# A change to a kernel

A Trainium2 kernel in raw Bass for eight cores. Each change is traced through the code before it is run; then its result is given, and at the end why.

## The inputs

From the reference program:

~~~python
kernel_name = 'mk_prb_d1_jaxref_1024_8d1682'
def setup_inputs(seed: int = 0):
    np.random.seed(seed)
    _w = jnp.asarray
    def _L0_attn_setup():
        import jax, jax.numpy as jnp
        import numpy as np
        HEADS = 16
        DIM_HEAD = 64
        SCALE = 8.0
        NUM_NULL_KV = 2
        NON_CAUSAL_PREFIX = 64
        LN_EPS = 1e-05
        def _l2norm(t):
            n = jnp.sqrt(jnp.sum(t * t, axis=-1, keepdims=True))
            return t / jnp.maximum(n, 1e-12)
        def _layer_norm(x, gamma):
            mu = jnp.mean(x, axis=-1, keepdims=True)
            var = jnp.mean((x - mu) ** 2, axis=-1, keepdims=True)
            return (x - mu) * jax.lax.rsqrt(var + LN_EPS) * gamma
        key = jax.random.key(seed)
        ks = jax.random.split(key, 6)
        b, n, dim = (2, 2048, 1024)
        inner = HEADS * DIM_HEAD
        return {'x': jax.random.normal(ks[0], (b, n, dim), jnp.float32), 'gamma': jnp.ones((dim,), jnp.float32), 'Wq': jax.random.normal(ks[1], (dim, inner), jnp.float32) * dim ** (-0.5), 'Wkv': jax.random.normal(ks[2], (dim, 2 * DIM_HEAD), jnp.float32) * dim ** (-0.5), 'q_scale': jnp.ones((DIM_HEAD,), jnp.float32), 'k_scale': jnp.ones((DIM_HEAD,), jnp.float32), 'null_kv': jax.random.normal(ks[3], (2, NUM_NULL_KV, DIM_HEAD), jnp.float32), 'Wout': jax.random.normal(ks[4], (inner, dim), jnp.float32) * inner ** (-0.5)}
    _L0_attn_in = _L0_attn_setup()
    def _L0_ffn_setup():
        import jax, jax.numpy as jnp
        import numpy as np
        EPS = 1e-05
        def _quantize(W):
            gamma = jnp.mean(jnp.abs(W))
            return jnp.clip(jnp.round(W / (gamma + EPS)), -1.0, 1.0)
        key = jax.random.key(seed)
        k_x, k_w1, k_b1, k_w2, k_b2 = jax.random.split(key, 5)
        n_embd = 1024
        d_ff = 4 * n_embd
        B, S = (4, 4096)
        bound1 = 1.0 / np.sqrt(n_embd)
        bound2 = 1.0 / np.sqrt(d_ff)
        x = jax.random.normal(k_x, (B, S, n_embd), dtype=jnp.float32)
        W1 = jax.random.uniform(k_w1, (d_ff, n_embd), jnp.float32, -bound1, bound1)
        b1 = jax.random.uniform(k_b1, (d_ff,), jnp.float32, -bound1, bound1)
        W2 = jax.random.uniform(k_w2, (n_embd, d_ff), jnp.float32, -bound2, bound2)
        b2 = jax.random.uniform(k_b2, (n_embd,), jnp.float32, -bound2, bound2)
        return {'x': x, 'W1': W1, 'b1': b1, 'W2': W2, 'b2': b2}
    _L0_ffn_in = _L0_ffn_setup()
    _d = {
        "L0_attn_x": _L0_attn_in["x"],
        "L0_attn_gamma": _L0_attn_in["gamma"],
        "L0_attn_Wq": _L0_attn_in["Wq"],
        "L0_attn_Wkv": _L0_attn_in["Wkv"],
        "L0_attn_q_scale": _L0_attn_in["q_scale"],
        "L0_attn_k_scale": _L0_attn_in["k_scale"],
        "L0_attn_null_kv": _L0_attn_in["null_kv"],
        "L0_attn_Wout": _L0_attn_in["Wout"],
        "L0_ffn_W1": _L0_ffn_in["W1"],
        "L0_ffn_b1": _L0_ffn_in["b1"],
        "L0_ffn_W2": _L0_ffn_in["W2"],
        "L0_ffn_b2": _L0_ffn_in["b2"],
    }
    _x0 = _d["L0_attn_x"]
    _d["L0_attn_x"] = jax.random.normal(jax.random.fold_in(jax.random.key(seed), 1), (8, 2048, 1024), dtype=_x0.dtype)
    del _x0
    return _d
~~~

## The kernel

This version passes the check below. Parts that the changes do not touch are left out, as marked.

~~~python
import contextlib
import numpy as np
import ml_dtypes
import concourse.bass as bass
import concourse.mybir as mybir
from concourse.bass_utils import run_bass_kernel_spmd
F32 = mybir.dt.float32
BF16 = mybir.dt.bfloat16
FP8 = mybir.dt.float8e4
F32R = mybir.dt.float32r
AF = mybir.ActivationFunctionType
ALU = mybir.AluOpType
# ... lines 13 to 16 left out
SCALE = 8.0
T, D, H, F, PRE = 2048, 1024, 16, 4096, 64
NT, ND, NF, NB, NP, BW = 16, 8, 32, 4, 8, 512
NJ = 128
def make_consts():
    t = np.arange(128)[None, :]
    kk = np.arange(128)[:, None]
    m0 = kk <= t
    m1 = m0 | ((t < PRE) & (kk < PRE))
    blk = np.zeros((128, 128), np.float32)
# ... lines 27 to 38 stand in the diff
MASKN = {}
for _s, (_b, _p, _c) in enumerate(STEPS):
# ... lines 41 to 44 left out
for _s, (_b, _p, _c) in enumerate(STEPS):
    AVS[_s + (3 if _c == 0 else 2)].append(_s)
for _l in AVS:
    _l.sort()
# ... lines 49 to 147 stand in the diff
for _u in range(NW):
    _l = 8 + _u * 48 // 10
    for _k in range(4):
        put(3, _l + _k, "w", _u, 2 * _k, 2 * _k + 2)
# ... lines 152 to 192 stand in the diff
    else:
# ... lines 194 to 242 stand in the diff
    W2r = dW2T.rearrange("(c p) d -> c p d", p=128)
    stack = contextlib.ExitStack()
    def sem(name):
        return stack.enter_context(nc.semaphore(name))
    def sb(name, shape, dtype):
        return stack.enter_context(nc.sbuf_tensor(name, shape, dtype))
    pst = contextlib.ExitStack()
    ps = pst.enter_context(nc.psum_tensor("ps", [128, 4, 512], F32))
    pav = pst.enter_context(nc.psum_tensor("pav", [128, 2, 512], F32))
# ... lines 252 to 256 left out
    QO = sb("QO", [128, ND, T], BF16)
    Wqb = sb("Wqb", [128, ND, D], BF16)
    stg = sb("stg", [128, 4, D], F32)
    atmp = sb("atmp", [128, D], BF16)
# ... lines 261 to 275 stand in the diff
    nks = sb("nks", [128, 2], F32)
    cmax = sb("cmax", [128, 1], F32)
    negC = sb("negC", [128, 1], F32)
    epsc = sb("epsc", [128, 1], F32)
    tiny = sb("tiny", [128, 1], F32)
    mv = sb("mv", [128, NB, 4, 2], F32)
    lnv = sb("lnv", [128, NB, 4], F32)
# ... lines 283 to 290 stand in the diff
    thr = sb("thr", [128, 2], F32)
# ... lines 292 to 310 stand in the diff
    r2 = contextlib.ExitStack()
    W1q = r2.enter_context(nc.sbuf_tensor("W1q", [128, ND, F], FP8))
    W2q = r2.enter_context(nc.sbuf_tensor("W2q", [128, NF, D], FP8))
    r3 = contextlib.ExitStack()
    attnT = r3.enter_context(nc.sbuf_tensor("attnT", [128, 6, 2, BW], BF16))
    khsT = r3.enter_context(nc.sbuf_tensor("khsT", [128, T], BF16))
    sq = r3.enter_context(nc.sbuf_tensor("sq", [128, 512], F32R))
    rs = r3.enter_context(nc.sbuf_tensor("rs", [128, 512], F32))
    qf = r3.enter_context(nc.sbuf_tensor("qf", [128, 2, 512], F32))
# ... lines 320 to 322 left out
    r3pad = r3.enter_context(nc.sbuf_tensor("r3pad", [128, 8, 1024], BF16))
    xw = r3.enter_context(nc.sbuf_tensor("xw", [128, 4, 512], F32))
# ... lines 325 to 337 stand in the diff
    s_s8r = sem("s_s8r")
    s_cmax = sem("s_cmax")
    s_negC = sem("s_negC")
    s_nksq = sem("s_nksq")
    s_nkmm = sem("s_nkmm")
# ... lines 343 to 352 stand in the diff
    s_wgp = sem("s_wgp")
# ... lines 354 to 359 stand in the diff
    s_mv = sem("s_mv")
    s_lnv = sem("s_lnv")
# ... lines 362 to 365 left out
    s_um = sem("s_um")
    s_sqa = sem("s_sqa")
    s_sqp = sem("s_sqp")
    s_qf = sem("s_qf")
    s_ss = sem("s_ss")
    s_uln = sem("s_uln")
    s_urs = sem("s_urs")
    s_khs = sem("s_khs")
# ... lines 374 to 381 stand in the diff
    s_avs = sem("s_avs")
    s_av = sem("s_av")
# ... lines 384 to 390 left out
    s_gmm = sem("s_gmm")
# ... lines 392 to 406 left out
    def bank(key):
        if key in WBANK:
            return pw[:, WBANK[key], :]
        if key[0] == "cm":
            return pav[:, 0, 256 * key[1]:256 * key[1] + 256]
        if key[0] == "v":
            return pav[:, 1, :]
        return ps[:, 2, :] if key[0] == "q" else ps[:, 3, :]
    def wait_mul(eng, key):
        if key[0] == "k":
            eng.wait_ge(s_khs, key[1] + 1)
        else:
            eng.wait_ge(s_qmul, NP * key[1] + key[2] + 1)
    def work_wait(pe, key):
# ... lines 421 to 438 stand in the diff
            pe.wait_ge(s_thr, 2)
    ACCB = [pav[:, 0, :], pav[:, 1, :], pw[:, 0, :], pw[:, 1, :]]
    def tensor(pe):
# ... lines 442 to 446 left out
                pe.wait_ge(s_xnT[k], 16 * b)
        def stage(s):
# ... lines 449 to 456 stand in the diff
                if g == 1:
                    pe.wait_ge(s_cen, 2)
                pe.wait_ge(s_od, 16)
                for c in range(ND):
                    if g == 0 and c < 4:
# ... lines 462 to 468 stand in the diff
                k = s[1]
                pe.wait_ge(s_id, 16)
                pe.wait_ge(s_xn, k + 1)
# ... lines 472 to 487 stand in the diff
                    work_wait(pe, s[:2])
                    pe.wait_ge(s_wkv, 2)
                    tokens_ready(B)
                for c in range(c0, c1):
                    mm = pe.matmul(bank(s[:2]), Wkk[:, c, :], xnT[:, c, B * BW:(B + 1) * BW],
# ... lines 493 to 521 left out
            elif kind == "ss":
# ... lines 523 to 525 left out
                if key in SQA:
                    pe.wait_ge(s_sqa, SQA[key] + 1)
                else:
                    pe.wait_ge(s_sqp, SQP[key] + 1)
                pe.matmul(bank(s), blkr[:], sq[:], start=True,
                          stop=True).then_inc(s_ss, 1)
# ... lines 532 to 539 stand in the diff
                if c0 == 0:
                    work_wait(pe, s[:2])
                    pe.wait_ge(s_wout, 16)
                    pe.wait_ge(s_oT[i % 4], 16 * (i // 4 + 1))
                for c in range(c0, c1):
                    mm = pe.matmul(bank(s[:2]), QO[:, c, i * 128:(i + 1) * 128], Wqb[:, c, hh * 512:hh * 512 + 512],
                                   start=(c == 0), stop=(c == ND - 1))
                if c1 == ND:
                    mm.then_inc(s_w, 1)
        def scores(st):
            b, p, c = STEPS[st]
            j0 = max(0, c - 4 * b) * 128
            if c == 0:
                pe.wait_ge(s_qmul, NP * b + p + 1)
# ... lines 554 to 561 stand in the diff
        def values(st):
            b, p, c = STEPS[st]
            pr = b * NP + p
            r = max(0, c - 4 * b)
            if c == 0:
                pe.wait_ge(s_v, b + 1)
# ... lines 568 to 575 stand in the diff
                    pe.wait_ge(s_mask, MASKN[st])
                for hh in range(2):
                    mm = pe.matmul(pav[:, hh, qt * 65:qt * 65 + 65],
                                   attnT[:, st % 6, hh, qt * 128:(qt + 1) * 128], vones[:, c, :],
# ... lines 580 to 594 stand in the diff
        for sl in range(NS + LAG):
            if sl < NS:
# ... lines 597 to 602 left out
        for g in range(NB):
            for fc in range(NF):
# ... lines 605 to 612 left out
                mm.then_inc(s_mm1, 1)
            for jj in range(4):
                for hh in range(2):
                    i = g * 4 + jj
# ... lines 617 to 623 stand in the diff
                        pe.wait_ge(s_y, n - 3)
                    if n >= NW:
                        pe.wait_ge(s_oT[jj], 16 * NB)
# ... lines 627 to 629 left out
                    for fc in range(NF):
# ... lines 631 to 634 left out
                        mm = pe.matmul(ACCB[n % 4], h_sb[:, fc, jj * 128:(jj + 1) * 128],
                                       W2q[:, fc, hh * 512:hh * 512 + 512], start=(fc == 0 and n < NW),
                                       stop=(fc == NF - 1))
                    mm.then_inc(s_acc, 1)
# ... lines 639 to 665 stand in the diff
            slot = u % 4
            ve.wait_ge(s_stg[slot], 16 * (u // 4 + 1))
# ... lines 668 to 696 left out
        def stage(s):
# ... lines 698 to 710 left out
            elif kind == "ln3":
# ... lines 712 to 727 left out
                ve.tensor_scalar(xnbf[:, k, :], xr_sb[:, k, :], rstd[:, B, k:k + 1], nmr[:, B, k:k + 1], ALU.mult,
                                 ALU.add).then_inc(s_xn, 1)
# ... lines 730 to 747 stand in the diff
                ve.tensor_copy(vones[:, 4 * B:4 * B + 4, 0:64],
# ... lines 749 to 763 stand in the diff
                                            ALU.mult, ALU.mult).then_inc(s_khs, 1)
                else:
                    b, p = key[1], key[2]
                    ve.tensor_tensor(QO[:, p, b * BW:(b + 1) * BW], src, rs[:],
                                     ALU.mult).then_inc(s_qmul, 1)
# ... lines 769 to 779 left out
                ve.tensor_scalar(thr[:], bank(("g2",))[:, 0:2], 0.5 / (F * D), 0.5 * Q_EPS, ALU.mult,
                                 ALU.add).then_inc(s_thr, 1)
                ve.tensor_scalar(nthr[:], bank(("g2",))[:, 0:2], -0.5 / (F * D), -0.5 * Q_EPS, ALU.mult,
                                 ALU.add).then_inc(s_thr, 1)
# ... lines 784 to 807 left out
        for n in range(2 * NT):
            i, hh = divmod(n, 2)
# ... lines 810 to 812 left out
            ve.tensor_tensor(stg[:, i % 4, hh * 512:hh * 512 + 512], ACCB[n % 4],
# ... lines 814 to 824 stand in the diff
            if kind == "ln2":
                B = s[1]
                if B == 0:
                    k = s[2]
                    ac.wait_ge(s_mv, k + 1)
                    ac.activation(lnv[:, 0, k:k + 1], mv[:, 0, k, 1:2], AF.Ln, bias=epsc[:, 0:1]).then_inc(s_lnv, 1)
# ... lines 831 to 837 left out
            elif kind == "nk":
# ... lines 839 to 841 left out
                ac.activation(nkr[:], nkl[:], AF.Exp, scale=-0.5).then_inc(s_nkr, 1)
            elif kind == "xt":
                k = s[1]
                ac.wait_ge(s_xt, k + 1)
                ac.activation(xnT[:, :, k * 128:(k + 1) * 128], psb[:, k, :].rearrange("p (c t) -> p c t", c=ND),
# ... lines 847 to 883 stand in the diff
            ac.activation(attnT[:, st % 6, :, j0:512], ps[:, 2 * (st % 2):2 * (st % 2) + 2, 0:512 - j0], AF.Exp,
                          bias=negC[:, 0:1]).then_inc(s_exp, 1)
        for s in PREL:
            stage(s)
        ac.wait_ge(s_negC, 1)
# ... lines 889 to 895 left out
        for g in range(NB):
            for fc in range(NF):
# ... lines 898 to 904 left out
                if g == 0 and fc == 24:
                    for j in range(4):
                        ac.wait_ge(s_oT[j], 16 * NB)
                if g > 0 and fc == 0:
# ... lines 909 to 918 stand in the diff
        gp.tensor_copy(Wvb[:], wkv32[:, :, 64:128]).then_inc(s_wkv, 1)
        def stage(s):
            kind = s[0]
# ... lines 922 to 954 stand in the diff
            if st in MASKN:
                b, p, c = STEPS[st]
                j0 = (c - 4 * b) * 128
# ... lines 958 to 963 left out
        gp.dma_start(out=b2_sb[:], in_=db2.broadcast_to([128, D])).then_inc(s_b2, 16)
        gp.wait_ge(s_b2, 16)
        for i in range(NT):
            gp.wait_ge(s_xf[i % 4], 16 * (i // 4 + 1))
            gp.tensor_tensor(stg[:, i % 4, :], stg[:, i % 4, :], b2_sb[:], ALU.add).then_inc(s_xb, 1)
# ... lines 969 to 978 stand in the diff
            nload[0] += 1
            if u >= NJ:
                return
            if u >= 4:
                sy.wait_ge(s_wfree, u - 3)
# ... lines 984 to 986 left out
        def stage(s):
# ... lines 988 to 997 left out
            elif kind == "xld":
                B = s[1]
# ... lines 1000 to 1021 left out
        for sl in range(NS + LAG):
            for s in SCHED[sl]:
                stage(s)
            for st in AVS[sl]:
                pr = pair_end(st)
# ... lines 1027 to 1033 stand in the diff
                        sy.dma_start_transpose(QO[:, :, i * 128:(i + 1) * 128], o_sb[:, k, :]).then_inc(s_oT[k], 16)
        for _ in range(NJ - NJA):
            load()
        sy.wait_ge(s_wfree, NJ)
# ... lines 1038 to 1076 left out
def kernel(L0_attn_x, L0_attn_gamma, L0_attn_Wq, L0_attn_Wkv, L0_attn_q_scale,
           L0_attn_k_scale, L0_attn_null_kv, L0_attn_Wout, L0_ffn_W1, L0_ffn_b1,
           L0_ffn_W2, L0_ffn_b2):
    def arr(a):
        return np.ascontiguousarray(a, dtype=np.float32)
    x = arr(np.asarray(L0_attn_x))
# ... lines 1083 to 1109 stand in the diff
~~~

## The check

Each version is built for the chip and then run in the instruction-level simulator with its race detector on. The run must end, and the outputs must be finite and agree with the reference within bounds. A version can fail by a data race, a semaphore race, a deadlock, NaN or inf, wrong values, a read of memory that it has not written, or a refusal by the build. The simulator fills memory that was never written with NaN and refuses most reads of bytes that still belong to an earlier tile.

## Change 1, to the kernel above

~~~diff
--- before.py
+++ after.py
@@ -27,12 +27,9 @@
     blk[0:64, 0:64] = 1.0
     blk[64:128, 64:128] = 1.0
     return {
-        "c_mask": np.stack([m0, m1], 1).astype(ml_dtypes.bfloat16),
-        "c_ones_d": np.full((128, 128), 1.0 / D, ml_dtypes.bfloat16),
-        "c_ones_f": np.ones((128, 128), np.float32),
-        "c_blk": blk,
         "c_ident": np.eye(128).astype(ml_dtypes.bfloat16),
-    }
+        "c_od_mask": np.concatenate([np.full((128, 128), 1.0 / D), m0, m1], 1).astype(ml_dtypes.bfloat16),
+    }, blk
 STEPS = [(b, p, c) for b in range(NB) for p in range(NP) for c in range(4 * b + 4)]
 NS = len(STEPS)
 FIRST = [STEPS.index((b, 0, 0)) for b in range(NB)] + [NS]
@@ -49,99 +46,87 @@
 def pair_end(st):
     b, p, c = STEPS[st]
     return b * NP + p if c == 4 * b + 3 else None
-NGROUP = [[(0, 2), (2, 4), (4, 6), (6, 8)], [(0, 2), (2, 4), (4, 6), (6, 8)], [(0, 2), (2, 4), (4, 8)], [(0, 8)]]
-NULLS = [(b, g) for b in range(NB) for g in range(len(NGROUP[b]))]
-NIDX = {key: n for n, key in enumerate(NULLS)}
-NCUM = [sum(len(NGROUP[a]) for a in range(b + 1)) for b in range(NB)]
-def null_of(b, p):
-    for g, (p0, p1) in enumerate(NGROUP[b]):
-        if p0 <= p < p1:
-            return NIDX[b, g]
 PREL = [("ln1", 0, 0), ("ln2", 0, 0), ("ln1", 0, 1), ("ln2", 0, 1), ("ln3", 0, 0), ("xt", 0), ("ln1", 0, 2),
         ("ln2", 0, 2), ("ln3", 0, 1), ("xt", 1), ("ln1", 0, 3), ("ln2", 0, 3), ("ln3", 0, 2), ("xt", 2),
-        ("ln3", 0, 3), ("wga", 0), ("wga", 1), ("wgp", 0, 2), ("wga", 2), ("xt", 3), ("wga", 3), ("wgp", 0, 3),
-        ("s8",), ("nk",), ("k", 0, 0, 8), ("cm", 0), ("sq", ("k", 0)), ("cen", 0), ("ss", ("k", 0)), ("rs", ("k", 0)),
-        ("mul", ("k", 0)), ("q", 0, 0, 0, 8), ("sq", ("q", 0, 0)), ("cen", 1), ("v", 0, 0), ("v", 0, 1),
-        ("ss", ("q", 0, 0)), ("rs", ("q", 0, 0)), ("mul", ("q", 0, 0)), ("nulls",),
-        ("q", 0, 1, 0, 4), ("wgp", 1, 0), ("wgp", 1, 1), ("wgp", 1, 2), ("wgp", 1, 3), ("xld", 1)]
+        ("s8",), ("nk",), ("ln3", 0, 3), ("xt", 3), ("wga", 0), ("wga", 1), ("wgp", 0, 2), ("wga", 2), ("wga", 3),
+        ("wgp", 0, 3), ("k", 0, 0, 8), ("sq", ("k", 0)), ("cm", 0), ("cen", 0), ("ss", ("k", 0)), ("ln", ("k", 0)),
+        ("ex", ("k", 0)), ("q", 0, 0, 0, 8), ("sq", ("q", 0, 0)), ("mul", ("k", 0)), ("v", 0, 0), ("v", 0, 1),
+        ("ss", ("q", 0, 0)), ("ln", ("q", 0, 0)), ("ex", ("q", 0, 0)), ("cen", 1), ("mul", ("q", 0, 0)),
+        ("v", 0, 2), ("v", 0, 3), ("q", 0, 1, 0, 8), ("nulls",), ("vev", 0), ("qf", ("q", 0, 1)),
+        ("sq", ("q", 0, 1))]
+PREL += [("wgp", g, j) for g in (1, 2, 3) for j in range(4)] + [("xld", 1)]
 SCHED = [[] for _ in range(NS + LAG)]
+SLOT = {s: -1 for s in PREL}
 def put(b, l, *stage):
     SCHED[FIRST[b] + l].append(stage)
+    SLOT[stage] = FIRST[b] + l
+EARLY = [("k", 0), ("k", 1), ("q", 1, 0)] + [("q", 0, p) for p in range(NP)]
+DIRECT = [("k", 0), ("q", 0, 0)]
 def put_chunk(b, l, key, parts):
     for k in range(parts):
         put(b, l + k, *key, k * 8 // parts, (k + 1) * 8 // parts)
     l += parts
-    if key[1] > 0:
-        put(b, l - 1, "qf", key)
-        l += 1
-    put(b, l - 1, "sq", key)
-    put(b, l, "ss", key)
-    put(b, l, "rs", key)
-    put(b, l + 1, "mul", key)
+    put(b, l, "qf", key)
+    if key in EARLY:
+        put(b, l, "sq", key)
+        put(b, l + 2, "ss", key)
+        put(b, l + 2, "ln", key)
+        put(b, l + 3, "ex", key)
+        put(b, l + 4, "mul", key)
+    else:
+        put(b, l + 1, "sq", key)
+        put(b, l + 3, "ss", key)
+        put(b, l + 4, "ln", key)
+        put(b, l + 5, "ex", key)
+        put(b, l + 6, "mul", key)
 def put_values(b, l, B):
     for k in range(4):
         put(b, l + k // 2, "v", B, k)
     put(b, l + 2, "vev", B)
-def put_null(b, l, B, g):
-    put(b, l, "null", B, g)
-    put(b, l + 1, "nexp", B, g)
 def put_ln(b, l, B, d):
     for k in range(4):
         put(b, l + d * k, "ln1", B, k)
     put(b, l + 4 * d, "ln2", B)
     for k in range(4):
         put(b, l + 4 * d + 1 + d * k, "ln3", B, k)
-put(0, 0, "q", 0, 1, 4, 8)
-put(0, 0, "sq", ("q", 0, 1))
-put(0, 0, "v", 0, 2)
-put(0, 0, "v", 0, 3)
-put(0, 0, "vev", 0)
-put(0, 0, "cm", 1)
-put(0, 0, "cen", 2)
-put(0, 1, "ss", ("q", 0, 1))
-put(0, 1, "rs", ("q", 0, 1))
+put(0, 0, "ss", ("q", 0, 1))
+put(0, 0, "ln", ("q", 0, 1))
+put(0, 1, "ex", ("q", 0, 1))
 put(0, 2, "mul", ("q", 0, 1))
-put(0, 2, "cen", 3)
-put_null(0, 3, 0, 0)
-for _g in (2, 3):
-    for _k in range(4):
-        put(0, 1 + 8 * (_g - 2) + _k, "wgp", _g, _k)
-    put(0, 5 + 8 * (_g - 2), "cm", _g)
-    put(0, 6 + 8 * (_g - 2), "cen", 2 * _g)
-    put(0, 8 + 8 * (_g - 2), "cen", 2 * _g + 1)
-for _p in range(2, NP):
-    put_chunk(0, 4 * _p - 6, ("q", 0, _p), 2)
-    if _p % 2 == 1:
-        put_null(0, 4 * _p - 2, 0, _p // 2)
-put_ln(0, 3, 1, 1)
-put(0, 13, "xld", 2)
-put_values(0, 21, 1)
-put_chunk(0, 24, ("k", 1), 2)
-put_chunk(0, 27, ("q", 1, 0), 2)
-put_chunk(1, 0, ("q", 1, 1), 2)
-put_null(1, 4, 1, 0)
-for _p in range(2, NP):
-    put_chunk(1, 6 * _p - 7, ("q", 1, _p), 4)
-    if _p % 2 == 1:
-        put_null(1, 6 * _p - 1, 1, _p // 2)
+for _g, _l in ((1, -1), (2, 2), (3, 6)):
+    if _g == 1:
+        PREL += [("cm", 1), ("cmc", 1), ("cen", 2)]
+        put(0, 1, "cen", 3)
+    else:
+        put(0, _l, "cm", _g)
+        put(0, _l + 1, "cmc", _g)
+        put(0, _l + 2, "cen", 2 * _g)
+        put(0, _l + 4, "cen", 2 * _g + 1)
+for _p, _l in zip(range(2, NP), (0, 4, 8, 11, 14, 18)):
+    put_chunk(0, _l, ("q", 0, _p), 2)
+put_ln(0, 5, 1, 1)
+put(0, 15, "xld", 2)
+put_chunk(0, 21, ("k", 1), 2)
+put_chunk(0, 24, ("q", 1, 0), 2)
+put_chunk(0, 28, ("q", 1, 1), 2)
+put_values(0, 30, 1)
 put_ln(1, 2, 2, 3)
 put(1, 28, "xld", 3)
-put_values(1, 41, 2)
-put_chunk(1, 44, ("k", 2), 4)
-put_chunk(1, 50, ("q", 2, 0), 4)
-put_chunk(1, 56, ("q", 2, 1), 4)
-put_null(2, 0, 2, 0)
+for _p in range(2, NP):
+    put_chunk(1, 6 * _p - 10, ("q", 1, _p), 4)
+put_chunk(1, 38, ("k", 2), 4)
+put_chunk(1, 44, ("q", 2, 0), 4)
+put_chunk(1, 50, ("q", 2, 1), 4)
+put_values(1, 55, 2)
 put_ln(2, 2, 3, 3)
-for _p in range(2, NP):
-    put_chunk(2, 6 * _p - 11, ("q", 2, _p), 4)
-put_null(2, 14, 2, 1)
-put_null(2, 38, 2, 2)
+put_chunk(1, 57, ("q", 2, 2), 4)
+for _p in range(3, NP):
+    put_chunk(2, 6 * _p - 18, ("q", 2, _p), 4)
 for _p in range(NP):
-    put_chunk(2, 37 + 6 * _p, ("q", 3, _p), 4)
-put(2, 85, "wold")
-put_chunk(2, 85, ("k", 3), 4)
-put_values(2, 91, 3)
-put_null(2, 94, 3, 0)
+    put_chunk(2, 30 + 6 * _p, ("q", 3, _p), 4)
+put(2, 77, "wold")
+put_chunk(2, 78, ("k", 3), 4)
+put_values(2, 86, 3)
 NW = 24
 for _u in range(4):
     put(3, 0, "wx", _u)
@@ -152,41 +137,42 @@
     put(3, _l + 4, "wadd", _u)
     put(3, _l + 5, "wst", _u)
     if _u + 4 < NW:
-        put(3, _l + 9, "wx", _u + 4)
+        put(3, _l + 14, "wx", _u + 4)
 def jobs(b, pairs, locs):
     for p in pairs:
         for l in locs:
             put(b, p * (4 * b + 4) + l, "job")
-jobs(0, range(3, NP), (2,))
-jobs(0, range(5, NP), (3,))
-jobs(1, range(NP), (2, 3, 4, 5))
-jobs(2, range(4), (2, 3, 4, 6, 7, 8))
-put(2, 48, "g1")
-put(2, 49, "g2")
-put(2, 50, "g3")
-jobs(2, range(4, NP), (3, 5, 7, 9))
-jobs(3, range(NP), (2, 4, 7, 10, 12))
+jobs(0, range(4, NP), (2,))
+jobs(1, range(6), (2, 3, 4, 5))
+jobs(1, range(6, NP), (2, 4, 5))
+jobs(2, range(6), (2, 4, 6, 7, 9))
+put(2, 68, "g1")
+put(2, 69, "g2")
+put(2, 71, "g3")
+jobs(2, range(6, NP), (2, 4, 6, 8, 10))
+jobs(3, range(NP), (2, 5, 8, 11))
 ORDER = list(PREL)
 for _s in range(NS + LAG):
     ORDER += SCHED[_s]
-POS = {s: i for i, s in enumerate(ORDER) if s[0] != "job"}
 NJA = sum(1 for s in ORDER if s[0] == "job")
 assert 96 <= NJA <= NJ
 UNITS = [s[1] for s in ORDER if s[0] == "ss"]
 UIDX = {key: n for n, key in enumerate(UNITS)}
 NU = len(UNITS)
-assert [s[1] for s in ORDER if s[0] == "sq"] == [s[1] for s in ORDER if s[0] == "rs"] == UNITS
-assert [s[1] for s in ORDER if s[0] == "mul"] == UNITS
+for _k in ("sq", "ln", "ex", "mul"):
+    assert [s[1] for s in ORDER if s[0] == _k] == UNITS
 assert [s[:-2] for s in ORDER if s[0] in ("k", "q") and s[-1] == 8] == UNITS
-SQP = {key: n for n, key in enumerate(k for k in UNITS if k[1] > 0)}
-SQA = {key: n for n, key in enumerate(k for k in UNITS if k[1] == 0)}
+COPIES = [s[1] for s in ORDER if s[0] == "qf"]
+QF = {key: n for n, key in enumerate(COPIES)}
+SQA = {key: n for n, key in enumerate(k for k in UNITS if k in EARLY)}
+SQP = {key: n for n, key in enumerate(k for k in UNITS if k not in EARLY)}
 WGP = {s[1:]: n for n, s in enumerate(s for s in ORDER if s[0] == "wgp")}
 OWNB = {("cm", 0), ("cm", 1), ("v", 0), ("q", 0, 0), ("ss", ("q", 0, 0))}
-RELEASE = {"null": "nexp", "g2": "g3", "w": "wadd", "v": "vev"}
 WBANK, WPREV = {}, {}
 _last = [None, None]
+_free = [-9, -9]
 for _s in ORDER:
-    if _s[0] in ("null", "g2", "cm", "ss"):
+    if _s[0] in ("g2", "cm", "ss"):
         _key = _s
     elif _s[0] in ("k", "q", "w", "v"):
         _key = _s[:3] if _s[0] == "q" else _s[:2]
@@ -194,49 +180,37 @@
         continue
     if _key in WBANK or _key in OWNB:
         continue
-    def _free(i):
-        k = _last[i]
-        if k is None:
-            return -1
-        if k[0] in ("k", "q"):
-            return POS["mul" if k in SQA else "qf", k]
-        if k[0] == "ss":
-            return POS["rs", k[1]]
-        if k[0] == "cm":
-            return POS["cen", 2 * k[1] + 1]
-        return POS[(RELEASE[k[0]],) + k[1:]]
-    _i = min((0, 1), key=_free)
-    assert _free(_i) < POS[_s], (_key, _last)
+    _i = 0 if _free[0] <= _free[1] else 1
+    assert _free[_i] <= SLOT[_s], (_key, _last)
     WBANK[_key], WPREV[_key] = _i, _last[_i]
     _last[_i] = _key
+    if _key[0] in ("k", "q"):
+        _free[_i] = SLOT["mul" if _key in DIRECT else "qf", _key]
+    elif _key[0] == "ss":
+        _free[_i] = SLOT["ln", _key[1]]
+    else:
+        _free[_i] = SLOT[({"cm": "cmc", "g2": "g3", "w": "wadd", "v": "vev"}[_key[0]],) + _key[1:]]
 def build_program():
     nc = bass.Bass("TRN2", target_bir_lowering=False)
     def din(name, shape):
         return nc.dram_tensor(name, shape, F32, kind="ExternalInput").ap()
     dx = din("x", [T, D])
-    dgamma = din("gamma", [128, ND])
-    dWq = din("Wq", [D, D])
-    dWkv = din("Wkv", [D, 128])
-    dqs2 = din("q_scale", [128, 1])
-    dks2 = din("k_scale", [128, 1])
-    dqsr = din("q_scale_row", [1, 64])
-    dksr = din("k_scale_row", [1, 64])
-    dnk = din("null_k", [128, 2])
-    dvn = din("null_v", [32, H, 65])
+    dWq = din("Wq", [4, 128, ND, 256])
+    dWkv = din("Wkv", [128, ND, 128])
+    dcfr = din("cfr", [128, 260])
+    dcfp = din("cfp", [128, 168])
+    dvn = din("null_v", [128, 4, 65])
     dWout = din("Wout", [D, D])
     dW1T = din("W1T", [D, F])
-    db1 = din("b1", [128, NF])
     dW2T = din("W2T", [F, D])
     db2 = din("b2", [1, D])
     dY = nc.dram_tensor("y", [T, D], F32, kind="ExternalOutput").ap()
     dcon = {}
-    for n, a in make_consts().items():
+    for n, a in make_consts()[0].items():
         dt = BF16 if a.dtype == ml_dtypes.bfloat16 else F32
         dcon[n] = nc.dram_tensor(n, list(a.shape), dt, kind="ExternalInput").ap()
     xr = dx.rearrange("(i p) d -> i p d", p=128)
     yr = dY.rearrange("(i p) d -> i p d", p=128)
-    Wqr = dWq.rearrange("(c p) e -> p c e", p=128)
-    Wkvr = dWkv.rearrange("(c p) e -> p c e", p=128)
     Woutr = dWout.rearrange("(c p) e -> p c e", p=128)
     ypr = nc.dram_tensor("ypart", [T, D], F32).ap().rearrange("(i p) d -> i p d", p=128)
     W1r = dW1T.rearrange("(c p) (q f) -> q c p f", p=128, q=4)
@@ -261,15 +235,14 @@
     Wkk = sb("Wkk", [128, ND, 128], BF16)
     Wvb = sb("Wvb", [128, ND, 64], BF16)
     blkr = sb("blkr", [128, 128], F32R)
-    mask = sb("mask", [128, 2, 128], BF16)
-    ones_d = sb("ones_d", [128, 128], BF16)
-    ones_f = sb("ones_f", [128, 128], F32)
-    b1_sb = sb("b1_sb", [128, NF], F32)
-    gam = sb("gam", [128, ND], F32)
-    qs2 = sb("qs2", [128, 1], F32)
-    ks2 = sb("ks2", [128, 1], F32)
+    od_mask = sb("od_mask", [128, 384], BF16)
+    ones_d = od_mask[:, 0:128]
+    mask = od_mask[:, 128:384].rearrange("p (m t) -> p m t", m=2)
+    cfp = sb("cfp", [128, 168], F32)
+    gam = cfp[:, 0:ND]
+    b1_sb = cfp[:, ND:ND + NF]
+    ones_f = cfp[:, 40:168]
     s8col = sb("s8col", [128, 1], F32)
-    nk = sb("nk", [128, 2], F32)
     nksq = sb("nksq", [128, 2], F32)
     nkl = sb("nkl", [128, 2], F32)
     nkr = sb("nkr", [128, 2], F32)
@@ -283,8 +256,8 @@
     rstd = sb("rstd", [128, NB, 4], F32)
     nmr = sb("nmr", [128, NB, 4], F32)
     bst = sb("bst", [128, 4, 2, 6], F32)
-    nexpT = sb("nexpT", [128, 2, BW], BF16)
-    nkst = sb("nkst", [128, 288], BF16)
+    cms = sb("cms", [128, 256], F32)
+    nkz = sb("nkz", [128, 640], BF16)
     rec = sb("rec", [128, 2, 4], F32)
     pabs = sb("pabs", [128, 64], F32)
     gcol = sb("gcol", [128, 2], F32)
@@ -292,19 +265,22 @@
     nthr = sb("nthr", [128, 2], F32)
     r1 = contextlib.ExitStack()
     vones = r1.enter_context(nc.sbuf_tensor("vones", [128, NT, 65], BF16))
-    vn = r1.enter_context(nc.sbuf_tensor("vn", [128, H, 65], BF16))
+    vn = r1.enter_context(nc.sbuf_tensor("vn", [128, 4, 65], BF16))
     r1.close()
     r1 = contextlib.ExitStack()
     b2_sb = r1.enter_context(nc.sbuf_tensor("b2_sb", [128, D], F32))
-    r1pad = r1.enter_context(nc.sbuf_tensor("r1pad", [128, 32], BF16))
     r2 = contextlib.ExitStack()
     wq32 = r2.enter_context(nc.sbuf_tensor("wq32", [128, ND, D], F32))
     xr_sb = r2.enter_context(nc.sbuf_tensor("xr_sb", [128, 4, D], F32))
     xnbf = r2.enter_context(nc.sbuf_tensor("xnbf", [128, 4, D], BF16))
-    qsr = r2.enter_context(nc.sbuf_tensor("qsr", [128, 64], F32))
-    ksr = r2.enter_context(nc.sbuf_tensor("ksr", [128, 64], F32))
+    cfr = r2.enter_context(nc.sbuf_tensor("cfr", [128, 260], F32))
+    blk = cfr[:, 0:128]
+    qsr = cfr[:, 128:192]
+    ksr = cfr[:, 192:256]
+    qs2 = cfr[:, 256:257]
+    ks2 = cfr[:, 257:258]
+    nk = cfr[:, 258:260]
     s8r = r2.enter_context(nc.sbuf_tensor("s8r", [128, 64], F32))
-    blk = r2.enter_context(nc.sbuf_tensor("blk", [128, 128], F32))
     ident = r2.enter_context(nc.sbuf_tensor("ident", [128, 128], BF16))
     wkv32 = r2.enter_context(nc.sbuf_tensor("wkv32", [128, ND, 128], F32))
     r2.close()
@@ -325,13 +301,10 @@
     r3.close()
     r3 = contextlib.ExitStack()
     h_sb = r3.enter_context(nc.sbuf_tensor("h_sb", [128, NF, BW], BF16))
-    s_const = sem("s_const")
-    s_rows = sem("s_rows")
     s_wkvl = sem("s_wkvl")
     s_wkv = sem("s_wkv")
-    s_early = sem("s_early")
-    s_gam = sem("s_gam")
-    s_vnz = sem("s_vnz")
+    s_cfr = sem("s_cfr")
+    s_cfp = sem("s_cfp")
     s_vn = sem("s_vn")
     s_set = sem("s_set")
     s_s8 = sem("s_s8")
@@ -343,10 +316,9 @@
     s_nkl = sem("s_nkl")
     s_nkr = sem("s_nkr")
     s_nks = sem("s_nks")
-    s_nkst = sem("s_nkst")
+    s_nkz = sem("s_nkz")
     s_id = sem("s_id")
     s_od = sem("s_od")
-    s_blk = sem("s_blk")
     s_blkr = sem("s_blkr")
     s_wq = [sem(f"s_wq{g}") for g in range(4)]
     s_wga = sem("s_wga")
@@ -354,6 +326,7 @@
     s_xt = sem("s_xt")
     s_xe = sem("s_xe")
     s_cm = sem("s_cm")
+    s_cmc = sem("s_cmc")
     s_cen = sem("s_cen")
     s_x = [sem(f"s_x{k}") for k in range(4)]
     s_bn = sem("s_bn")
@@ -374,8 +347,6 @@
     s_qmul = sem("s_qmul")
     s_vmm = sem("s_vmm")
     s_v = sem("s_v")
-    s_nsc = sem("s_nsc")
-    s_nexp = sem("s_nexp")
     s_score = sem("s_score")
     s_exp = sem("s_exp")
     s_mask = sem("s_mask")
@@ -421,18 +392,16 @@
         last = WPREV.get(key)
         if last is None:
             return
-        if last[0] == "null":
-            pe.wait_ge(s_nexp, NIDX[last[1:]] + 1)
-        elif last in SQP:
-            pe.wait_ge(s_qf, SQP[last] + 1)
-        elif last in SQA:
+        if last in QF:
+            pe.wait_ge(s_qf, QF[last] + 1)
+        elif last[0] in ("k", "q"):
             wait_mul(pe, last)
         elif last[0] == "ss":
             pe.wait_ge(s_uln, UIDX[last[1]] + 1)
         elif last[0] == "v":
             pe.wait_ge(s_v, last[1] + 1)
         elif last[0] == "cm":
-            pe.wait_ge(s_cen, 2 * last[1] + 2)
+            pe.wait_ge(s_cmc, last[1])
         elif last[0] == "w":
             pe.wait_ge(s_wadd, last[1] + 1)
         else:
@@ -449,8 +418,8 @@
             kind = s[0]
             if kind == "nk":
                 pe.wait_ge(s_nksq, 1)
-                pe.wait_ge(s_blk, 16)
-                pe.matmul(pav[:, 1, 508:510], blk[:], nksq[:], start=True, stop=True).then_inc(s_nkmm, 1)
+                pe.wait_ge(s_cfr, 16)
+                pe.matmul(pav[:, 1, 508:510], blk, nksq[:], start=True, stop=True).then_inc(s_nkmm, 1)
             elif kind == "cm":
                 g = s[1]
                 work_wait(pe, s)
@@ -462,7 +431,7 @@
                         pe.wait_ge(s_wga, c + 1)
                     elif c % 2 == 0:
                         pe.wait_ge(s_wgp, WGP[g, c // 2] + 1)
-                    mm = pe.matmul(bank(s)[:, 0:256], ones_d[:], Wqb[:, c, g * 256:g * 256 + 256],
+                    mm = pe.matmul(bank(s)[:, 0:256], ones_d, Wqb[:, c, g * 256:g * 256 + 256],
                                    start=(c == 0), stop=(c == ND - 1))
                 mm.then_inc(s_cm, 1)
             elif kind == "xt":
@@ -472,16 +441,6 @@
                 for c in range(ND):
                     tr = pe.transpose(psb[:, k, c * 128:(c + 1) * 128], xnbf[:, k, c * 128:(c + 1) * 128], ident[:])
                 tr.then_inc(s_xt, 1)
-            elif kind == "null":
-                b, g = s[1], s[2]
-                p0, p1 = NGROUP[b][g]
-                work_wait(pe, s)
-                pe.wait_ge(s_nkst, 2)
-                pe.wait_ge(s_qmul, NP * b + p1)
-                for p in range(p0, p1):
-                    mm = pe.matmul(bank(s)[0:32, :], nkst[:, 32 * p:32 * p + 32], QO[:, p, b * BW:(b + 1) * BW],
-                                   start=(p == p0), stop=(p == p1 - 1))
-                mm.then_inc(s_nsc, 1)
             elif kind == "k":
                 B, c0, c1 = s[1], s[2], s[3]
                 if c0 == 0:
@@ -532,8 +491,8 @@
             elif kind == "g2":
                 work_wait(pe, s)
                 pe.wait_ge(s_gcol, 2)
-                pe.wait_ge(s_const, 16 * 3)
-                pe.matmul(bank(s)[:, 0:2], ones_f[:], gcol[:], start=True, stop=True).then_inc(s_gmm, 1)
+                pe.wait_ge(s_cfp, 16)
+                pe.matmul(bank(s)[:, 0:2], ones_f, gcol[:], start=True, stop=True).then_inc(s_gmm, 1)
             elif kind == "w":
                 u, c0, c1 = s[1], s[2], s[3]
                 i, hh = divmod(u, 2)
@@ -554,8 +513,19 @@
                 pe.wait_ge(s_khs, b + 1)
             if st >= 2:
                 pe.wait_ge(s_exp, st - 1)
+            o = 0
+            if c == 4 * b + 3:
+                o = 128
+                if st == 3:
+                    pe.wait_ge(s_nkz, 1)
+                for qt in range(4):
+                    for hh in range(2):
+                        pe.matmul(ps[:, 2 * (st % 2) + hh, 0:128],
+                                  nkz[64 * hh:64 * hh + 64, qt * 128:(qt + 1) * 128],
+                                  QO[64 * hh:64 * hh + 64, p, b * BW + qt * 128:b * BW + (qt + 1) * 128],
+                                  start=(qt == 0), stop=(qt == 3))
             for hh in range(2):
-                mm = pe.matmul(ps[:, 2 * (st % 2) + hh, 0:512 - j0],
+                mm = pe.matmul(ps[:, 2 * (st % 2) + hh, o:o + 512 - j0],
                                khsT[64 * hh:64 * hh + 64, c * 128:(c + 1) * 128],
                                QO[64 * hh:64 * hh + 64, p, b * BW + j0:(b + 1) * BW], start=True, stop=True)
             mm.then_inc(s_score, 1)
@@ -568,8 +538,8 @@
                 if pr > 0:
                     pe.wait_ge(s_evac, pr)
                 else:
-                    pe.wait_ge(s_cen, 4)
-                    pe.wait_ge(s_nkl, 1)
+                    pe.wait_ge(s_cmc, 1)
+                    pe.wait_ge(s_cen, 2)
             pe.wait_ge(s_exp, st + 1)
             for qt in range(3, r - 1, -1):
                 if qt == r and st in MASKN:
@@ -580,15 +550,12 @@
                                    start=(c == 0 and qt == 3), stop=False, skip_group_check=True)
             mm.then_inc(s_avs, 1)
             if pair_end(st) is not None:
-                n = null_of(b, p)
-                pe.wait_ge(s_nexp, n + 1)
                 if pr == 0:
                     pe.wait_ge(s_vn, 16)
-                    pe.wait_ge(s_set, 3)
                 for qt in range(4):
                     for hh in range(2):
-                        mm = pe.matmul(pav[:, hh, qt * 65:qt * 65 + 65], nexpT[:, n % 2, qt * 128:(qt + 1) * 128],
-                                       vn[:, 2 * p + hh, :], start=False, stop=True, skip_group_check=True)
+                        mm = pe.matmul(pav[:, hh, qt * 65:qt * 65 + 65], attnT[:, st % 6, hh, 256:384],
+                                       vn[:, qt, :], start=False, stop=True, skip_group_check=True)
                 mm.then_inc(s_av, 1)
         for s in PREL:
             stage(s)
@@ -617,7 +584,6 @@
                     n = 2 * i + hh
                     if n == 0:
                         pe.wait_ge(s_evac, NB * NP)
-                        pe.wait_ge(s_nexp, len(NULLS))
                         pe.wait_ge(s_thr, 2)
                         pe.wait_ge(s_wadd, NW)
                     if n >= 4:
@@ -639,27 +605,22 @@
     def vector(ve):
         ve.memset(epsc[:], LN_EPS).then_inc(s_set, 1)
         ve.memset(tiny[:], TINY).then_inc(s_set, 1)
-        ve.memset(nexpT[:], 0.0).then_inc(s_set, 1)
         ve.memset(vones[:, :, 64:65], 1.0).then_inc(s_set, 1)
-        ve.memset(nkst[:], 0.0).then_inc(s_set, 1)
+        ve.memset(nkz[:], 0.0).then_inc(s_set, 1)
         njob = [0]
         def nulls():
-            ve.wait_ge(s_rows, 32)
-            ve.scalar_tensor_tensor(s8r[:], qsr[:], SCALE, ksr[:], ALU.mult, ALU.mult).then_inc(s_s8r, 1)
+            ve.scalar_tensor_tensor(s8r[:], qsr, SCALE, ksr, ALU.mult, ALU.mult).then_inc(s_s8r, 1)
             ve.wait_ge(s_s8r, 1)
             ve.reduce_max(cmax[:], s8r[:], axis=AX.X, apply_absolute_value=True).then_inc(s_cmax, 1)
             ve.wait_ge(s_cmax, 1)
             ve.tensor_scalar(negC[:], cmax[:], -1.0, None, ALU.mult).then_inc(s_negC, 1)
             ve.wait_ge(s_nkr, 1)
             ve.wait_ge(s_s8, 1)
-            ve.scalar_tensor_tensor(nks[:], nk[:], s8col[:, 0:1], nkr[:], ALU.mult, ALU.mult).then_inc(s_nks, 1)
+            ve.scalar_tensor_tensor(nks[:], nk, s8col[:, 0:1], nkr[:], ALU.mult, ALU.mult).then_inc(s_nks, 1)
             ve.wait_ge(s_nks, 1)
-            ve.wait_ge(s_set, 5)
-            win = nkst[:].rearrange("k (g s) -> k g s", s=36)
-            for hh in range(2):
-                r0 = 64 * hh
-                ve.tensor_copy(win[r0:r0 + 64, :, 2 * hh:2 * hh + 2],
-                               nks[r0:r0 + 64, :].unsqueeze(1).broadcast_to([64, 8, 2])).then_inc(s_nkst, 1)
+            ve.wait_ge(s_set, 4)
+            ve.tensor_copy(nkz[:].rearrange("k (g s) -> k g s", s=160)[:, :, 0:2],
+                           nks[:].unsqueeze(1).broadcast_to([128, 4, 2])).then_inc(s_nkz, 1)
         def job():
             u = njob[0]
             njob[0] += 1
@@ -730,18 +691,28 @@
             elif kind == "nulls":
                 nulls()
             elif kind == "s8":
-                ve.wait_ge(s_early, 16 * 3)
-                ve.scalar_tensor_tensor(s8col[:], qs2[:], SCALE, ks2[:], ALU.mult, ALU.mult).then_inc(s_s8, 1)
-                ve.wait_ge(s_blk, 16)
-                ve.tensor_copy(blkr[:], blk[:]).then_inc(s_blkr, 1)
+                ve.wait_ge(s_cfr, 16)
+                ve.scalar_tensor_tensor(s8col[:], qs2, SCALE, ks2, ALU.mult, ALU.mult).then_inc(s_s8, 1)
+                ve.tensor_copy(blkr[:], blk).then_inc(s_blkr, 1)
             elif kind == "nk":
-                ve.tensor_tensor(nksq[:], nk[:], nk[:], ALU.mult).then_inc(s_nksq, 1)
+                ve.tensor_tensor(nksq[:], nk, nk, ALU.mult).then_inc(s_nksq, 1)
+            elif kind == "cmc":
+                g = s[1]
+                ve.wait_ge(s_cm, g + 1)
+                if g > 1:
+                    ve.wait_ge(s_cen, 2 * g)
+                ve.tensor_copy(cms[:], bank(("cm", g))[:, 0:256]).then_inc(s_cmc, 1)
             elif kind == "cen":
                 p = s[1]
-                ve.wait_ge(s_cm, p // 2 + 1)
+                if p < 2:
+                    ve.wait_ge(s_cm, 1)
+                    m = bank(("cm", 0))
+                else:
+                    ve.wait_ge(s_cmc, p // 2)
+                    m = cms[:]
                 w = Wqb[:, :, p * 128:(p + 1) * 128]
-                m = bank(("cm", p // 2))[:, 128 * (p % 2):128 * (p % 2) + 128]
-                ve.tensor_tensor(w, w, m.unsqueeze(1).broadcast_to([128, ND, 128]), ALU.subtract).then_inc(s_cen, 1)
+                ve.tensor_tensor(w, w, m[:, 128 * (p % 2):128 * (p % 2) + 128].unsqueeze(1).broadcast_to(
+                    [128, ND, 128]), ALU.subtract).then_inc(s_cen, 1)
             elif kind == "vev":
                 B = s[1]
                 ve.wait_ge(s_vmm, B + 1)
@@ -749,15 +720,16 @@
                                bank(("v", B))[:, 0:256].rearrange("p (k e) -> p k e", k=4)).then_inc(s_v, 1)
             elif kind == "qf":
                 key = s[1]
+                n = QF[key]
                 ve.wait_ge(s_um, UIDX[key] + 1)
-                if SQP[key] >= 2:
-                    wait_mul(ve, UNITS[UIDX[key] - 2])
-                ve.tensor_copy(qf[:, SQP[key] % 2, :], bank(key)).then_inc(s_qf, 1)
-            elif kind == "mul" and (s[1] in SQA or s[1][0] == "k"):
+                if n >= 2:
+                    wait_mul(ve, COPIES[n - 2])
+                ve.tensor_copy(qf[:, n % 2, :], bank(key)).then_inc(s_qf, 1)
+            elif kind == "mul" and (s[1] in EARLY or s[1][0] == "k"):
                 key = s[1]
                 u = UIDX[key]
                 ve.wait_ge(s_urs, u + 1)
-                src = bank(key) if key in SQA else qf[:, SQP[key] % 2, :]
+                src = bank(key) if key in DIRECT else qf[:, QF[key] % 2, :]
                 if key[0] == "k":
                     ve.wait_ge(s_s8, 1)
                     ve.scalar_tensor_tensor(khsT[:, key[1] * BW:(key[1] + 1) * BW], src, s8col[:, 0:1], rs[:],
@@ -814,11 +786,9 @@
                              stg[:, i % 4, hh * 512:hh * 512 + 512], ALU.add).then_inc(s_y, 1)
     def scalar(ac):
         ac.dma_start(out=ident[:], in_=dcon["c_ident"]).then_inc(s_id, 16)
-        ac.dma_start(out=gam[:], in_=dgamma).then_inc(s_gam, 16)
-        ac.dma_start(out=ones_d[:], in_=dcon["c_ones_d"]).then_inc(s_od, 16)
-        ac.dma_start(out=blk[:], in_=dcon["c_blk"]).then_inc(s_blk, 16)
-        for t, src in ((qs2, dqs2), (ks2, dks2), (nk, dnk)):
-            ac.dma_start(out=t[:], in_=src).then_inc(s_early, 16)
+        ac.dma_start(out=cfp[:], in_=dcfp).then_inc(s_cfp, 16)
+        ac.dma_start(out=cfr[:], in_=dcfr).then_inc(s_cfr, 16)
+        ac.dma_start(out=od_mask[:], in_=dcon["c_od_mask"]).then_inc(s_od, 16)
         ac.wait_ge(s_set, 2)
         def stage(s):
             kind = s[0]
@@ -847,37 +817,34 @@
                               AF.Copy).then_inc(s_xe, 1)
             elif kind == "wga":
                 c = s[1]
-                ac.wait_ge(s_gam, 16)
+                ac.wait_ge(s_cfp, 16)
                 ac.wait_ge(s_wq[0], 16)
                 ac.mul(Wqb[:, c, 0:256], wq32[:, c, 0:256], gam[:, c:c + 1]).then_inc(s_wga, 1)
             elif kind == "sq" and s[1] in SQA:
-                u = UIDX[s[1]]
-                ac.wait_ge(s_um, u + 1)
+                key = s[1]
+                u = UIDX[key]
+                if key in DIRECT:
+                    ac.wait_ge(s_um, u + 1)
+                    src = bank(key)
+                else:
+                    ac.wait_ge(s_qf, QF[key] + 1)
+                    src = qf[:, QF[key] % 2, :]
                 if u > 0:
                     ac.wait_ge(s_ss, u)
-                ac.activation(sq[:], bank(s[1]), AF.Square).then_inc(s_sqa, 1)
-            elif kind == "rs":
+                ac.activation(sq[:], src, AF.Square).then_inc(s_sqa, 1)
+            elif kind == "ln":
                 u = UIDX[s[1]]
                 ac.wait_ge(s_ss, u + 1)
                 if u > 0:
                     wait_mul(ac, UNITS[u - 1])
                 ac.activation(rs[:], bank(("ss", s[1])), AF.Ln, bias=tiny[:, 0:1]).then_inc(s_uln, 1)
+            elif kind == "ex":
+                u = UIDX[s[1]]
                 ac.wait_ge(s_uln, u + 1)
                 ac.activation(rs[:], rs[:], AF.Exp, scale=-0.5).then_inc(s_urs, 1)
-            elif kind == "nexp":
-                b, g = s[1], s[2]
-                n = NIDX[b, g]
-                ac.wait_ge(s_nsc, n + 1)
-                ac.wait_ge(s_set, 3)
-                ac.wait_ge(s_negC, 1)
-                if n >= 2:
-                    b2, g2 = NULLS[n - 2]
-                    ac.wait_ge(s_av, NP * b2 + NGROUP[b2][g2][1])
-                ac.activation(nexpT[0:32, n % 2, :], bank(("null", b, g))[0:32, :], AF.Exp,
-                              bias=negC[0:32, 0:1]).then_inc(s_nexp, 1)
         def exps(st):
             b, p, c = STEPS[st]
-            j0 = max(0, c - 4 * b) * 128
+            j0 = min(256, max(0, c - 4 * b) * 128)
             ac.wait_ge(s_score, st + 1)
             if st >= 6:
                 ac.wait_ge(s_avs, st - 5)
@@ -909,10 +876,6 @@
                     ac.wait_ge(s_acc, 8 * g)
                 ac.activation(h_sb[:, fc, :], ps[:, k % 4, :], AF.Relu, bias=b1_sb[:, fc:fc + 1]).then_inc(s_h, 1)
     def gpsimd(gp):
-        gp.wait_ge(s_x[1], 16)
-        gp.dma_start(out=qsr[:], in_=dqsr.broadcast_to([128, 64])).then_inc(s_rows, 16)
-        gp.dma_start(out=ksr[:], in_=dksr.broadcast_to([128, 64])).then_inc(s_rows, 16)
-        gp.memset(vn[:], 0.0).then_inc(s_vnz, 1)
         gp.wait_ge(s_wkvl, 16)
         gp.tensor_copy(Wkk[:].rearrange("p c (e d) -> p c e d", e=2),
                        wkv32[:, :, 0:64].unsqueeze(2).broadcast_to([128, ND, 2, 64])).then_inc(s_wkv, 1)
@@ -922,33 +885,30 @@
             if kind == "wgp":
                 g, j = s[1], s[2]
                 if WGP[g, j] == 0:
-                    gp.wait_ge(s_gam, 16)
+                    gp.wait_ge(s_cfp, 16)
                 gp.wait_ge(s_wq[g], 16)
                 gp.tensor_tensor(Wqb[:, 2 * j:2 * j + 2, g * 256:g * 256 + 256],
                                  wq32[:, 2 * j:2 * j + 2, g * 256:g * 256 + 256],
                                  gam[:, 2 * j:2 * j + 2].unsqueeze(2).broadcast_to([128, 2, 256]),
                                  ALU.mult).then_inc(s_wgp, 1)
                 if (g, j) == (0, 3):
-                    for t, src in ((mask, dcon["c_mask"]), (ones_f, dcon["c_ones_f"]), (b1_sb, db1)):
-                        gp.dma_start(out=t[:], in_=src).then_inc(s_const, 16)
-                    gp.wait_ge(s_vnz, 1)
-                    gp.dma_start(out=vn[0:32, :, :], in_=dvn).then_inc(s_vn, 16)
+                    gp.dma_start(out=vn[:], in_=dvn).then_inc(s_vn, 16)
             elif kind == "sq" and s[1] in SQP:
-                u, n = UIDX[s[1]], SQP[s[1]]
+                u, n = UIDX[s[1]], QF[s[1]]
                 gp.wait_ge(s_qf, n + 1)
                 gp.wait_ge(s_ss, u)
                 gp.tensor_tensor(sq[:], qf[:, n % 2, :], qf[:, n % 2, :], ALU.mult).then_inc(s_sqp, 1)
             elif kind == "mul" and s[1] in SQP and s[1][0] == "q":
                 b, p = s[1][1], s[1][2]
                 gp.wait_ge(s_urs, UIDX[s[1]] + 1)
-                gp.tensor_tensor(QO[:, p, b * BW:(b + 1) * BW], qf[:, SQP[s[1]] % 2, :], rs[:],
+                gp.tensor_tensor(QO[:, p, b * BW:(b + 1) * BW], qf[:, QF[s[1]] % 2, :], rs[:],
                                  ALU.mult).then_inc(s_qmul, 1)
             elif kind == "wold":
                 gp.wait_ge(s_um, NU - 1)
                 gp.dma_start(out=Wqb[:], in_=Woutr).then_inc(s_wout, 16)
         for s in PREL:
             stage(s)
-        gp.wait_ge(s_const, 16 * 3)
+        gp.wait_ge(s_od, 16)
         for st in range(NS):
             for s in SCHED[st]:
                 stage(s)
@@ -969,10 +929,9 @@
     def sync(sy):
         for k in range(4):
             sy.dma_start(out=xr_sb[:, k, :], in_=xr[k]).then_inc(s_x[k], 16)
-        sy.dma_start(out=wkv32[:], in_=Wkvr).then_inc(s_wkvl, 16)
+        sy.dma_start(out=wkv32[:], in_=dWkv).then_inc(s_wkvl, 16)
         for g in range(4):
-            sy.dma_start(out=wq32[:, :, g * 256:g * 256 + 256],
-                         in_=Wqr[:, :, g * 256:g * 256 + 256]).then_inc(s_wq[g], 16)
+            sy.dma_start(out=wq32[:, :, g * 256:g * 256 + 256], in_=dWq[g]).then_inc(s_wq[g], 16)
         nload = [0]
         def load():
             u = nload[0]
@@ -1027,7 +986,6 @@
                 if pr is not None and pr % NP == NP - 1:
                     b = pr // NP
                     sy.wait_ge(s_score, FIRST[b + 1])
-                    sy.wait_ge(s_nsc, NCUM[b])
                     sy.wait_ge(s_evac, pr + 1)
                     for k in range(4):
                         i = 4 * b + k
@@ -1083,27 +1041,27 @@
     B = x.shape[0]
     nc = _get_prog()
     qs, ks, nkv = arr(L0_attn_q_scale), arr(L0_attn_k_scale), arr(L0_attn_null_kv)
-    null_v = np.zeros((32, H, 65), np.float32)
-    for h in range(H):
-        null_v[2 * h:2 * h + 2, h, 0:64] = nkv[1]
-        null_v[2 * h:2 * h + 2, h, 64] = 1.0
+    null_v = np.zeros((128, 4, 65), np.float32)
+    for t in range(4):
+        null_v[32 * t:32 * t + 2, t, 0:64] = nkv[1]
+        null_v[32 * t:32 * t + 2, t, 64] = 1.0
+    consts, blk = make_consts()
+    nk = np.concatenate([nkv[0].T, nkv[0].T], axis=0)
     shared = {
-        "gamma": arr(arr(L0_attn_gamma).reshape(ND, 128).T),
-        "Wq": arr(L0_attn_Wq),
-        "Wkv": arr(L0_attn_Wkv),
-        "q_scale": arr(np.concatenate([qs, qs]).reshape(128, 1)),
-        "k_scale": arr(np.concatenate([ks, ks]).reshape(128, 1)),
-        "q_scale_row": arr(qs.reshape(1, 64)),
-        "k_scale_row": arr(ks.reshape(1, 64)),
-        "null_k": arr(np.concatenate([nkv[0].T, nkv[0].T], axis=0)),
+        "Wq": arr(arr(L0_attn_Wq).reshape(ND, 128, 4, 256).transpose(2, 1, 0, 3)),
+        "Wkv": arr(arr(L0_attn_Wkv).reshape(ND, 128, 128).transpose(1, 0, 2)),
+        "cfr": arr(np.concatenate([blk, np.tile(qs, (128, 1)), np.tile(ks, (128, 1)),
+                                   np.concatenate([qs, qs]).reshape(128, 1),
+                                   np.concatenate([ks, ks]).reshape(128, 1), nk], axis=1)),
+        "cfp": arr(np.concatenate([arr(L0_attn_gamma).reshape(ND, 128).T, arr(L0_ffn_b1).reshape(NF, 128).T,
+                                   np.ones((128, 128), np.float32)], axis=1)),
         "null_v": null_v,
         "Wout": arr(L0_attn_Wout),
         "W1T": arr(arr(L0_ffn_W1).T),
-        "b1": arr(arr(L0_ffn_b1).reshape(NF, 128).T),
         "W2T": arr(arr(L0_ffn_W2).T),
         "b2": arr(arr(L0_ffn_b2).reshape(1, D)),
     }
-    shared.update(make_consts())
+    shared.update(consts)
     in_maps = [dict(shared, x=np.ascontiguousarray(x[b])) for b in range(B)]
     res = run_bass_kernel_spmd(nc, in_maps, core_ids=list(range(B)))
     return np.stack([r["y"] for r in res.results], axis=0)
~~~

### Trace

1. Hunks, in order.
- Constants: `c_od_mask` packs `ones_d` and both masks; `blk` is returned separately.
- Schedule: `NGROUP`/`NULLS` and the null stages go. `rs` splits into `ln` and `ex`, `cmc`, `EARLY`, `DIRECT` and `SLOT` are new, and the job slots and `g1`/`g2`/`g3` move.
- Work banks: `_free` now compares slots.
- Inputs and buffers: packed `cfr` and `cfp`, re-laid `Wq`, `Wkv` and `vn`; new `cms` and `nkz`; `nexpT`, `nkst` and `r1pad` go.
- Semaphores: new `s_cfr`, `s_cfp`, `s_cmc`, `s_nkz`; `s_nsc`, `s_nexp`, `s_const` and others go.
- PE: null scores move into the `c == 4*b+3` score bank; null values, at the pair end as before, now read `attnT`.
- Vector, scalar, gpsimd, sync and host: matching edits.

2. Null scores. `nkz` is 640 wide, viewed with `s=160`, so nonzero columns start at 0, 160, 320 and 480. Slices `qt*128` put these at local 0, 32, 64 and 96. Four matmuls with `start=(qt == 0)` fill columns 0:128 of one bank per `hh`. The ordinary scores then start at `o=128` with `start=True`. By the Trainium skill's PSUM page that clears bits over the whole bank but no data, and the null group is already finished. Columns 0:256 are therefore all written.

3. The exp. `j0 = min(256, 384) = 256` reads `ps[..., 0:256]` into `attnT[..., 256:512]`. Nulls land in 256:384, real scores in 384:512. Null values read `attnT[:, st % 6, hh, 256:384]` with `vn[:, qt, :]`, which is nonzero only in rows 32qt and 32qt+1. Other rows hold exp(-C) times zero. The host `null_v` matches, so the arithmetic holds.

4. Does removing `s_nkl` before the first values leave `pav[:, 1, 508:510]` in contention? `nkl` feeds `nkr`, then `nks`, then `nkz`; moreover `pe.wait_ge(s_exp, st + 1)` follows scalar work that itself waits on `s_negC`, after the prelude. The vector sets `negC` before its `s_nkr` wait, but the scalar's `nk` stage waits internally to produce `nkr` from `nkl` before any exp. That closes it.

5. `cms` reuse. `cmc 2` (slot 3) waits `s_cen >= 4`; `cen 3` is at slot 1. `cmc 3` (slot 7) waits 6; `cen 5` is at slot 6. `cm 1` waits `s_cen >= 2`, with `cen 1` earlier in the prelude. Each wait looks back.

6. Work banks. Prelude: `k 0` takes 0, its `ss` takes 1, `q 0 1` takes 0. Slot 0: `ss q01` takes 0 (free after `ln`, slot 0), `q02` takes 1 (free at `qf`, slot 2). Slot 2: `cm 2` takes 0, free 3. Slot 6: frees are [6, 4], so `cm 3` takes 1. Slot 30: `v 1` finds [28, 30] and takes 0. Slot 89: `q22` finds 89 after `vev 2` in the same slot, allowed by `<=` and ordered after it. Slot 165: `g2` finds a bank freed at 164. No assertion fires. `SLOT` lacks `("cm",1)`, but `OWNB` skips it.

7. `rs` and `qf`. For `q02..q07`, `ln` falls at 4, 8, 12, 15, 18, 22 and `mul` at 6, 10, 14, 17, 20, 24, so each `ln` finds the previous `mul` earlier. `qf` of `q05` (13) needs `mul q03` (10). `s_qmul` changes from vector to gpsimd at `q 1 1`, and `ln` waits for the preceding `mul`, so the increments stay ordered.

8. Space. The first `r2` set is 32768 + 16384 + 8192 + 1040 + 256 + 256 + 4096 = 62992 bytes, under the 65536 of `W1q` plus `W2q`. The smaller `vn` keeps the first `r1` set (2600) below `b2_sb` (4096), so `r1pad` is not needed for that.

9. Jobs and `g1`. `thr` scales by `0.5 / (F * D)`, with F*D = 4194304. One `[128, 1024]` staged tile has 131072 elements, so each weight needs 32 tiles and both need 64, matching `pabs` of 64 columns and `NJ = 128` (a sum pass, then a quantizing pass). `thr` holds both weights, so 64 jobs must precede `g1`.

10. Old count: 5 + 3 in block 0, 32 in block 1, 4 x 6 = 24 in block 2, total 64. The last was at local slot 36 + 8 = 44; `g1` was at 48.

11. New count. Block 0: `jobs(0, range(4, NP), (2,))` gives 4. Block 1: 6 x 4 + 2 x 3 = 30. Block 2: `jobs(2, range(6), (2, 4, 6, 7, 9))` gives 30. The total is again 64. Pair 5 starts at 5 x 12 = 60, so its jobs sit at 62, 64, 66, 67 and 69. `put(2, 68, "g1")` stands before the one at 69. Only 4 + 30 + 25 + 4 = 63 jobs precede `g1`.

12. Can another order rescue it? `SCHED` is indexed by slot, so calling `jobs` before `put` does not move slot 69 ahead of 68. Every engine's printed loop walks `SCHED[sl]` by slot. The vector's own loop and the bodies of `job` and `g1` are left out, but `njob` counts in vector code and the job waits `s_stg` with `ve`, so the vector runs the 64th job after `g1`.

13. What does `g1` meet? It sums `pabs`, written by vector jobs. The Trainium skill's VectorE page says a same-engine read after write needs a semaphore, so the passing version must have `g1` wait for all 64 sums. The exact wait line is omitted. With a count of 64, the vector sits at `g1` with 63 and cannot reach the job that supplies the last. `s_gcol` stays at 0, `g2` at slot 69 blocks PE at `pe.wait_ge(s_gcol, 2)`, and everything follows. Were the wait tied to fewer jobs, column 63 would be read unwritten.

14. Remaining places. The `od_mask` wait `s_od` replaces `s_const` on gpsimd, `ones_f` has `s_cfp`, and `b1_sb` shares that load with `gam`, long landed before the FFN. The removed `s_rows` wait is replaced by `s_cfr` in the earlier `s8` stage.

15. Weighing: the null rewrite and banks trace clean. The one fault is `g1` at slot 68, one job early on every schedule. The forecast is a hang at `g1`; an unwritten `pabs` column is the less likely alternative, since the wait itself is unseen.

Verdict before the run: it deadlocks (chance of passing: 10 in 100).

### Result

The version was refused by the build.

~~~text
ValueError: Tensor name 'cfp' already used (TensorDebugInfo(tensor_name='cfp', format='NC', shape=VecI64([128, 168])))
  line 1042, in kernel: nc = _get_prog()
  line 1033, in _get_prog: _CACHE["full"] = build_program()
  line 241, in build_program: cfp = sb("cfp", [128, 168], F32)
  line 222, in sb: return stack.enter_context(nc.sbuf_tensor(name, shape, dtype))
~~~

## Trying a fix

The message says that the name `cfp` is already used when line 241 allocates the `[128, 168]` SBUF tensor. Earlier in `build_program`, `dcfp = din("cfp", [128, 168])` gave that name to a DRAM input, and DRAM and on-chip tensors share one name space. The change introduced both. `cfr` has the same clash, still unreached: `din("cfr", [128, 260])` and the `r2` tensor. Distinct names are needed; renaming the SBUF side leaves the host keys in `shared` matching the inputs. Behind this stands the fault of steps 11 to 13: job 64 sits at local slot 69, after `g1` at 68, while `g1` likely needs all 64 sums. Slots 70, 71 and 72 for `g1`, `g2` and `g3` supply the order and precede the next job at 74.

~~~diff
--- before.py
+++ after.py
@@ -147,7 +147,7 @@
 jobs(1, range(6, NP), (2, 4, 5))
 jobs(2, range(6), (2, 4, 6, 7, 9))
-put(2, 68, "g1")
-put(2, 69, "g2")
-put(2, 71, "g3")
+put(2, 70, "g1")
+put(2, 71, "g2")
+put(2, 72, "g3")
 jobs(2, range(6, NP), (2, 4, 6, 8, 10))
 jobs(3, range(NP), (2, 5, 8, 11))
@@ -239,5 +239,5 @@
     ones_d = od_mask[:, 0:128]
     mask = od_mask[:, 128:384].rearrange("p (m t) -> p m t", m=2)
-    cfp = sb("cfp", [128, 168], F32)
+    cfp = sb("cfp_sb", [128, 168], F32)
     gam = cfp[:, 0:ND]
     b1_sb = cfp[:, ND:ND + NF]
@@ -274,5 +274,5 @@
     xr_sb = r2.enter_context(nc.sbuf_tensor("xr_sb", [128, 4, D], F32))
     xnbf = r2.enter_context(nc.sbuf_tensor("xnbf", [128, 4, D], BF16))
-    cfr = r2.enter_context(nc.sbuf_tensor("cfr", [128, 260], F32))
+    cfr = r2.enter_context(nc.sbuf_tensor("cfr_sb", [128, 260], F32))
     blk = cfr[:, 0:128]
     qsr = cfr[:, 128:192]
~~~

Both name clashes go, and all 64 first-pass jobs precede `g1`. The work banks still fit: at slot 71 `g2` takes the bank free since 68, `q 3 7` takes the one free since 70, and the `ss` at 73 finds the first free at 72. The risk is a fault in the large rewrite that the refusal hid, in a left-out wait or in buffer reuse. The printed waits trace clean, so a pass is more likely than not. Chance of passing: 72 in 100.

The patched version passed the check.

The run confirms that both name clashes are gone and that the moved slots build and run; the patched version was not run on a chip. The renames cure the fault and give up nothing. The host side would serve as well: the two `din` strings with their `shared` keys. Moving `g1`, `g2` and `g3` rests on left-out job and `g1` lines. No run tested the move alone, so its need is not proven.

## Why change 1 failed

A tensor name given, as here, to `dram_tensor`, `sbuf_tensor` or `psum_tensor` may be used once in the program, and inputs and on-chip buffers share the name space. The message shows this builder rule. The earlier kernel kept the names apart: `gamma` against `gam`, `b1` against `b1_sb`, `null_k` against `nk`, `c_mask` against `mask`, `c_blk` against `blk`.

On a chip. The build refuses this version, so no program exists and nothing reaches a chip.

The trace in hindsight. Step 8 reached the new allocations and added up only their bytes; no step compared names. Step 1 noted "packed `cfr` and `cfp`", and later steps took up only their sizes and waits. Setting each `din("...")` against each `sb("...")` or `nc.sbuf_tensor("...")` shows exactly two equal pairs among the printed lines.

The count in steps 9 to 13 holds: 63 jobs stand before `g1` at slot 68 and the 64th is at 69. The hang is not shown, because no run had distinct names together with the old slots. Step 13's "must" about the unseen wait was an inference, and step 15 put the hang first although a build refusal comes before any deadlock. Step 15's "The one fault is `g1` at slot 68" is false, since the two name clashes stand in the same version.

Step 3's "Other rows hold exp(-C) times zero" is also too broad: for query tile `qt`, the rows that belong to the other three tiles hold exponentials of real null scores. `vn[:, qt, :]` is zero in those rows too, so that step's conclusion stands.

To carry over. When a change adds or merges inputs and on-chip buffers, list every name string given to `dram_tensor`, `sbuf_tensor` and `psum_tensor` and look for any repeat in the whole list, before tracing any schedule.
